# A change to a kernel

A Trainium2 kernel in Tile. Each change is traced through the code before it is run; then its result is given, and at the end why.

## The inputs

From the reference program:

~~~python
kernel_name = 'mk_gnn_resnorm_d2_gnn_r8_4ca959'
~~~

The reference program's inputs, by name, type and shape:

~~~text
x: float32 [1250, 512]
src: int32 [40000]
dst: int32 [40000]
edge_attr_64: float32 [40000, 64]
L0_gnn_ln1_g: float32 [512]
L0_gnn_ln1_b: float32 [512]
L0_gnn_Wl: float32 [512, 512]
L0_gnn_Wr: float32 [512, 512]
L0_gnn_att: float32 [8, 64]
L0_gnn_gat_bias: float32 [512]
L0_gnn_ln2_g: float32 [512]
L0_gnn_ln2_b: float32 [512]
L0_gnn_W1: float32 [512, 2048]
L0_gnn_b1: float32 [2048]
L0_gnn_W2: float32 [2048, 512]
L0_gnn_b2: float32 [512]
L1_gnn_W_e: float32 [64, 512]
L1_gnn_b_e: float32 [512]
L1_gnn_W1: float32 [512, 1024]
L1_gnn_b1: float32 [1024]
L1_gnn_g1: float32 [1024]
L1_gnn_beta1: float32 [1024]
L1_gnn_W2: float32 [1024, 512]
L1_gnn_b2: float32 [512]
L1_gnn_g2: float32 [512]
L1_gnn_beta2: float32 [512]
L1_gnn_eps: float32 []
~~~

## The kernel

This version passes the check below. Parts that the changes do not touch are left out, as marked.

~~~python
from contextlib import ExitStack
import concourse.bass as bass
import concourse.tile as tile
from concourse import mybir
from concourse._compat import with_exitstack
F32 = mybir.dt.float32
BF16 = mybir.dt.bfloat16
I32 = mybir.dt.int32
AF = mybir.ActivationFunctionType
OP = mybir.AluOpType
AX = mybir.AxisListType
PSUM = bass.MemoryType.PSUM
DRAM = bass.MemoryType.DRAM
P = 128
N = 1250
D = 512
HEADS = 8
CH = D // HEADS
E = 40000
ED = 64
FF = 4 * D
KD = D // P
NB = 10
PN = [128] * 9 + [98]
# ... lines 25 to 32 left out
BIG = 1e30
# ... lines 34 to 36 left out
def general_path(ctx, tc, x, src, dst, edge_attr, ln1_g, ln1_b, Wl, Wr, att, gat_bias,
# ... lines 38 to 41 left out
    def after(ins, others, why):
        for o in others:
            tc.add_manual_dep(ins.ins, o.ins.name, sync_dep, reason=why)
# ... lines 45 to 48 left out
        tc.declare_no_dep(s.ins, group=group, reason="rows are unique")
# ... lines 50 to 52 left out
    def gather(rows, table, idx):
        return nc.gpsimd.indirect_dma_start(
            out=rows, out_offset=None, in_=table,
            in_offset=bass.IndirectOffsetOnAxis(ap=idx, axis=0))
    dram = ctx.enter_context(tc.tile_pool(name="dram", bufs=1, space=DRAM))
    xl_t = dram.tile([N, D], F32, name="xl_t")
# ... lines 59 to 62 left out
    xb_t = dram.tile([N, D], F32, name="xb_t")
    agg_t = dram.tile([N, D], F32, name="agg_t")
    aggc_t = dram.tile([NT, D], F32, name="aggc_t")
    const = ctx.enter_context(tc.tile_pool(name="const", bufs=1))
# ... lines 67 to 69 left out
    def row(ap, n, name, pool=const):
        t = pool.tile([P, n], F32, name=name)
        nc.sync.dma_start(t, bass.AP(tensor=ap.tensor, offset=ap.offset, ap=[[0, P], [1, n]]))
        return t
    jp = const.tile([P, P], I32, name="jp")
    nc.gpsimd.iota(jp, pattern=[[1, P]], base=0, channel_multiplier=-1)
    ident = const.tile([P, P], F32, name="ident")
    nc.vector.tensor_scalar(ident, jp, 0.0, None, op0=OP.is_equal)
# ... lines 78 to 80 left out
    nc.vector.tensor_scalar(lower, jp, 0.0, None, op0=OP.is_lt)
    upper = const.tile([P, P], F32, name="upper")
    nc.vector.tensor_scalar(upper, jp, 0.0, None, op0=OP.is_gt)
    shift = const.tile([P, P], F32, name="shift")
    nc.vector.tensor_scalar(shift, jp, 1.0, None, op0=OP.is_equal)
    ones = const.tile([P, 1], F32, name="ones")
    nc.vector.memset(ones, 1.0)
    ln_eps = const.tile([P, 1], F32, name="ln_eps")
# ... lines 89 to 93 left out
    first = const.tile([P, 3], F32, name="first")
# ... lines 95 to 99 left out
    be_b = row(b_e, D, "be_b")
    eps1 = row(eps, 1, "eps1")
    nc.vector.tensor_scalar(eps1, eps1, 1.0, None, op0=OP.add)
    cols = const.tile([P, 52], F32, name="cols")
    with tc.tile_pool(name="colsp", bufs=1) as cp, tc.tile_pool(name="colsq", bufs=1, space=PSUM) as cq:
        rows = cp.tile([52, P], F32, name="rows")
        at = 0
# ... lines 107 to 109 left out
        pt = cq.tile([P, 52], F32, name="pt")
# ... lines 111 to 114 left out
    def row_stats(pool, mv, b, t):
        st = pool.tile([P, 6], F32, name="st", bufs=3)
# ... lines 117 to 119 left out
        nc.scalar.activation(rs, var, AF.Sqrt, bias=ln_eps)
        nc.vector.reciprocal(rs, rs)
    with tc.tile_pool(name="fillp", bufs=1) as fp:
# ... lines 123 to 134 left out
    with ExitStack() as s1:
        wp = s1.enter_context(tc.tile_pool(name="wp", bufs=1))
        np_ = s1.enter_context(tc.tile_pool(name="np", bufs=2))
        nq = s1.enter_context(tc.tile_pool(name="nq", bufs=1, space=PSUM))
        wl = wp.tile([P, KD, D], F32, name="wl")
        nc.sync.dma_start(wl, Wl.rearrange("(k p) d -> p k d", p=P))
        wr = wp.tile([P, KD, D], F32, name="wr")
        nc.sync.dma_start(wr, Wr.rearrange("(k p) d -> p k d", p=P))
# ... lines 143 to 149 stand in the diff
        s_i = sp.tile([EP, ET], I32, name="s_i")
        nc.sync.dma_start(s_i, src.rearrange("(p t) -> p t", p=EP))
        d_f = sp.tile([EP, ET], F32, name="d_f")
        nc.vector.tensor_copy(d_f, d_i)
        hi_i = sp.tile([EP, ET], I32, name="hi_i")
        nc.vector.tensor_scalar(hi_i, d_i, LOB, None, op0=OP.arith_shift_right)
        lo_i = sp.tile([EP, ET], I32, name="lo_i")
# ... lines 157 to 195 left out
                    same = sw.tile([EP, EP], BF16, name="same")
# ... lines 197 to 216 left out
        mv = np_.tile([P, NB, 2], F32, name="mv", bufs=1)
# ... lines 218 to 220 left out
        rs = np_.tile([P, NB], F32, name="rs", bufs=1)
# ... lines 222 to 229 left out
            pt = nq.tile([P, KD, P], F32, name="pt1")
            for k in range(KD):
                nc.tensor.transpose(pt[:, k, :pn], h[:pn, k * P:(k + 1) * P], ident[:pn, :pn])
            hT = np_.tile([P, KD, P], F32, name="hT")
            nc.scalar.copy(hT[:, :, :pn], pt[:, :, :pn])
            for w, table in ((wl, xl_t), (wr, xr_t)):
                pm = nq.tile([P, D], F32, name="pm")
                for k in range(KD):
                    nc.tensor.matmul(pm[:pn], hT[:, k, :pn], w[:, k, :], start=(k == 0), stop=(k == KD - 1))
                o = np_.tile([P, D], F32, name="xo", bufs=3)
# ... lines 240 to 246 left out
    G = 8
# ... lines 248 to 251 left out
        ep = s2.enter_context(tc.tile_pool(name="ep", bufs=2))
# ... lines 253 to 276 left out
            pb = psum.tile([P, 4, P], F32, name="pb")
# ... lines 278 to 290 left out
                xr = ep.tile([P, 4, D], F32, name="xr", bufs=3)
# ... lines 292 to 301 left out
            pd = eq.tile([G * HEADS, P], F32, name="pd", tag="ptr")
# ... lines 303 to 357 left out
    x1 = ffx.tile([P, NB, D], F32, name="x1")
    mv = ffx.tile([P, NB, 2], F32, name="mv3")
# ... lines 360 to 392 left out
        begin = mp.tile([1, NT], F32, name="begin")
# ... lines 394 to 419 left out
            pa = mq.tile([P, D], F32, name="pa")
# ... lines 421 to 437 left out
            den = mw.tile([P, 2, HEADS], F32, name="den")
            nc.vector.tensor_mul(den[:pn, 0, :], w[:pn, 0, :], tb[:pn, D:D + HEADS])
            nc.vector.tensor_mul(den[:pn, 1, :], w[:pn, 1, :], sm[:pn, 0:HEADS])
            rd = mw.tile([P, HEADS], F32, name="rd")
# ... lines 442 to 460 left out
        rs = mp.tile([P, NB], F32, name="rs3")
        inverse_std(rs, mv[:, :, 1])
        mv2 = mp.tile([P, NB, 2], F32, name="mv4")
# ... lines 464 to 480 left out
                pu = hq.tile([P, 512], F32, name="pu", bufs=3)
# ... lines 482 to 488 left out
                py = hq.tile([P, D], F32, name="py")
# ... lines 490 to 503 left out
            xb = mw.tile([P, D], F32, name="xb")
# ... lines 505 to 507 left out
    vp = ctx.enter_context(tc.tile_pool(name="vp", bufs=1))
    v1 = vp.tile([P, KD, 2 * D], F32, name="v1")
    nc.sync.dma_start(v1, V1.rearrange("(k p) f -> p k f", p=P))
    v2 = vp.tile([P, 2 * KD, D], F32, name="v2")
# ... lines 512 to 516 left out
        we = fp.tile([P, D], F32, name="we", bufs=1)
# ... lines 518 to 521 left out
            ea = fp.tile([P, 4, ED], F32, name="ea")
# ... lines 523 to 552 left out
    with ExitStack() as s5:
        lp = s5.enter_context(tc.tile_pool(name="lp", bufs=1))
        lw = s5.enter_context(tc.tile_pool(name="lw", bufs=3))
        lq = s5.enter_context(tc.tile_pool(name="lq", bufs=2, space=PSUM))
# ... lines 557 to 560 left out
        hT = lp.tile([P, KD, N], F32, name="hT5")
# ... lines 562 to 578 left out
        def layer(src_t, nk, w, nf, bias, gain, beta, name):
            z = lp.tile([P, nf, N], F32, name=name)
            mv = lp.tile([P, nf, 2], F32, name=name + "mv")
            for f in range(nf):
                st = lw.tile([P, 3, 6], F32, name="st5")
# ... lines 584 to 602 left out
        mv = lp.tile([P, NB, 2], F32, name="mv6")
        nc.vector.memset(mv, 0.0)
        for b in range(NB):
# ... lines 606 to 609 left out
            xv = x_sb[:pn, b, :]
            nc.vector.tensor_add(xv, xv, pt[:pn])
            row_stats(lw, mv, b, xv)
        rs = lp.tile([P, NB], F32, name="rs6")
        inverse_std(rs, mv[:, :, 1])
        for b in range(NB):
            pn = PN[b]
            o = lw.tile([P, D], F32, name="o6")
# ... lines 618 to 630 stand in the diff
def parts(k, most):
    n = -(-k // most)
    cut = [k * i // n for i in range(n + 1)]
    return [(a, b - a) for a, b in zip(cut, cut[1:])]
@with_exitstack
def gnn_kernel(ctx, tc, x, src, dst, edge_attr, ln1_g, ln1_b, Wl, Wr, att, gat_bias,
               ln2_g, ln2_b, W1, b1, W2, b2, W_e, b_e, V1, c1, g1, beta1, V2, c2, g2, beta2,
# ... lines 638 to 640 left out
    no_sync = mybir.DependencyInfo(mybir.DependencyClass.NoSync, mybir.DependencyReason.DATA)
    def after(ins, others, why):
        for o in others:
            tc.add_manual_dep(ins.ins, o.ins.name, sync_dep, reason=why)
# ... lines 645 to 648 left out
        tc.declare_no_dep(s.ins, group=group, reason="rows are unique")
        tc.add_to_no_dep_group(group, s.ins)
        return s
    def gather(rows, table, idx):
        return nc.gpsimd.indirect_dma_start(
            out=rows, out_offset=None, in_=table,
            in_offset=bass.IndirectOffsetOnAxis(ap=idx, axis=0))
    dram = ctx.enter_context(tc.tile_pool(name="dram", bufs=1, space=DRAM))
    xl_t = dram.tile([N + 1, XW], F32, name="xl_t")
    hn_t = dram.tile([N, D], F32, name="hn_t")
    xx_t = dram.tile([N, 2 * D], F32, name="xx_t")
    tab_t = dram.tile([NP, 4], F32, name="tab_t")
    const = ctx.enter_context(tc.tile_pool(name="const", bufs=1))
    def row(ap, n, name, pool=const):
        t = pool.tile([P, n], F32, name=name)
        nc.sync.dma_start(t, bass.AP(tensor=ap.tensor, offset=ap.offset, ap=[[0, P], [1, n]]))
        return t
    jp = const.tile([P, P], I32, name="jp")
    nc.gpsimd.iota(jp, pattern=[[1, P]], base=0, channel_multiplier=-1)
    ident = const.tile([P, P], F32, name="ident")
    nc.vector.tensor_scalar(ident, jp, 0.0, None, op0=OP.is_equal)
    ones = const.tile([P, P], F32, name="ones")
    nc.vector.memset(ones, 1.0)
    ln_eps = const.tile([P, 1], F32, name="ln_eps")
    nc.vector.memset(ln_eps, LN_EPS)
    def inverse_std(rs, var):
        nc.scalar.activation(rs, var, AF.Sqrt, bias=ln_eps[:rs.shape[0]])
        nc.vector.reciprocal(rs, rs)
    def row_stats(pool, mv, t):
        st = pool.tile([P, 6], F32, name="st", bufs=3)
        n = t.shape[0]
        nc.vector.bn_stats(st[:n], t)
        nc.vector.bn_aggr(mv, st[:n])
    v_i = const.tile([P, NB], I32, name="v_i")
    v_c = const.tile([P, NB], I32, name="v_c")
    w_i = const.tile([P, NB], I32, name="w_i")
# ... lines 685 to 690 stand in the diff
        kq = s0.enter_context(tc.tile_pool(name="kq", bufs=1, space=PSUM))
        d_i = kp.tile([EP, ET], I32, name="d_i")
        nc.sync.dma_start(d_i, dst.rearrange("(p t) -> p t", p=EP))
        d2_i = kp.tile([EP, ET], I32, name="d2_i")
        nc.vector.memset(d2_i, float(1 << 20))
# ... lines 696 to 700 left out
        wl = kp.tile([P, KD, D + HEADS], F32, name="wl")
        nc.sync.dma_start(wl[:, :, 0:D], Wl.rearrange("(k p) d -> p k d", p=P))
        att_b = row(att, D, "att_b", kp)
        rows = kp.tile([68, P], F32, name="rows")
        at = 0
        for v, n in ((b1, 16), (c1, 8), (g1, 8), (beta1, 8), (c2, 4), (g2, 4), (beta2, 4),
# ... lines 707 to 712 stand in the diff
            hp = s1.enter_context(tc.tile_pool(name="hp", bufs=1))
            lo_i = hp.tile([EP, ET], I32, name="lo_i")
            hi_i = hp.tile([EP, ET], I32, name="hi_i")
            nc.vector.tensor_scalar(hi_i, d_i, LOB, None, op0=OP.arith_shift_right)
            nc.vector.tensor_scalar(lo_i, d_i, LO - 1, None, op0=OP.bitwise_and)
# ... lines 718 to 730 left out
            pt = kq.tile([P, 68], F32, name="pt", tag="s")
# ... lines 732 to 745 left out
        lw = s0.enter_context(tc.tile_pool(name="lw", bufs=2))
        lq = s0.enter_context(tc.tile_pool(name="lq", bufs=2, space=PSUM))
# ... lines 748 to 751 left out
        mv = lw.tile([P, NB, 2], F32, name="mv", bufs=1)
# ... lines 753 to 755 left out
        rs = lw.tile([P, NB], F32, name="rs", bufs=1)
# ... lines 757 to 763 left out
        def project():
            hT = kp.tile([P, KD, N], F32, name="hT")
            zero = kp.tile([1, HEADS, CX], F32, name="zero")
            nc.vector.memset(zero, 0.0)
            nc.vector.memset(zero[:, :, CH:], -BIG)
            nc.sync.dma_start(xl_t[N:N + 1, :], zero.rearrange("p h c -> p (h c)"))
            for n0, nn in NCH:
                blocks = range(n0 // P, (n0 + nn + P - 1) // P)
                for k in range(KD):
                    pt = lq.tile([P, 512], F32, name="pt1")
                    for b in blocks:
                        pn = PN[b]
                        nc.tensor.transpose(pt[:, b * P - n0:b * P - n0 + pn], hn[:pn, b, k * P:(k + 1) * P],
                                            ident[:pn, :pn])
                    nc.scalar.activation(hT[:, k, n0:n0 + nn], pt[:, :nn], AF.Identity,
                                         scale=cols[:, 52 + k:53 + k], bias=cols[:, 56 + k:57 + k])
                for b in blocks:
                    pn = PN[b]
                    ns = slice(b * P, b * P + pn)
                    o = lw.tile([P, HEADS, CX], F32, name="xo", bufs=3)
                    pm = lq.tile([P, D], F32, name="pm", bufs=1)
                    ps = lq.tile([P, HEADS], F32, name="ps", bufs=1)
# ... lines 786 to 795 stand in the diff
            for j in range(2):
                nc.tensor.matmul(pl[32 * q:32 * q + 32, j, :], cv[:, j, :], hsel[:, q, :], start=True, stop=True)
        rec = kp.tile([P, NB, 4], F32, name="rec")
        nc.vector.memset(rec, 0.0)
        nc.vector.tensor_copy(rec[:, :, 0:2], pl.rearrange("p j b -> p b j"))
        nid = kp.tile([P, NB], F32, name="nid")
# ... lines 802 to 821 left out
        puts = [scatter(tab_t, rank_i[:, b:b + 1], rec[:, b, :], NP - 1, "tab") for b in range(NB)]
        xx = kp.tile([P, NB, D], F32, name="xx")
        for j, (o, vec) in enumerate(((xx, gatb_b), (x_sb, b2_b))):
            for b0, b1_ in ((0, 3), (3, 6), (6, 9), (9, 10)):
                pn = PN[b0]
                nc.vector.tensor_tensor(o[:pn, b0:b1_, :], x_sb[:pn, b0:b1_, :],
                                        vec[:pn, None, :].to_broadcast([pn, b1_ - b0, D]), op=OP.add)
            cs = slice(j * D, j * D + D)
            nc.sync.dma_start(xx_t[0:1152, cs].rearrange("(b p) d -> p b d", p=P), o[:, 0:9, :])
            nc.sync.dma_start(xx_t[1152:N, cs], o[:PN[9], 9, :])
# ... lines 832 to 837 stand in the diff
        first = kp.tile([P, NB], F32, name="first")
# ... lines 839 to 845 stand in the diff
        s_n = kp.tile([P, KS], I32, name="s_n")
        src_v = src.rearrange("(e o) -> e o", o=1)
        for b in range(NB):
            gather(s_n[:, KO[b]:KO[b] + KB[b]], src_v, w_i[:, b:b + 1])
        kk = kp.tile([P, KS], F32, name="kk")
# ... lines 851 to 854 left out
        for b in range(NB):
            ks = slice(KO[b], KO[b] + KB[b])
            nc.vector.tensor_scalar(kk[:, ks], kk[:, ks], skip[:, b:b + 1], None, op0=OP.subtract)
            nc.vector.tensor_scalar(ok[:, ks], kk[:, ks], 0.0, None, op0=OP.is_ge)
            nc.vector.scalar_tensor_tensor(ok[:, ks], kk[:, ks], so[:, b, 1:2], ok[:, ks], op0=OP.is_lt, op1=OP.mult)
        s_f = kp.tile([P, KS], F32, name="s_f")
# ... lines 861 to 907 stand in the diff
        V, A, T, G = (inorder(e) for e in (nc.vector, nc.scalar, nc.tensor, nc.gpsimd))
        def get(rows, table, idx):
            return G.indirect_dma_start(out=rows, out_offset=None, in_=table,
# ... lines 911 to 918 stand in the diff
        V.memset(none, -NEG)
# ... lines 920 to 931 stand in the diff
        def load_ffn(ins):
            for k in range(KD):
                after(nc.sync.dma_start(w1[:, k, :], W1[k * P:(k + 1) * P, :]), [ins], "behind the first gathers")
# ... lines 935 to 986 stand in the diff
                    A.activation(uT, pu, AF.Gelu, bias=cols[:, f:f + 1])
                    uTs.append(uT)
# ... lines 989 to 1023 stand in the diff
            for j in range(cn):
                at = KO[g["b"]] + g["k0"] + c0 + j
# ... lines 1026 to 1031 stand in the diff
                            zn.rearrange("p n (h c) -> p (n h) c", c=CX), axis=AX.X, op=OP.add)
            g["xg"].append(xg)
        def softmax(g):
            n, S, blk = g["n"], g["S"], g["blk"]
            m_old = blk["m"]
            m = sp.tile([P, HEADS], F32, name="m")
            V.tensor_reduce(m, S[:, :n, :].rearrange("p n h -> p h n"), axis=AX.X, op=OP.max)
            V.tensor_tensor(m, m, m_old, op=OP.max)
            V.tensor_copy(S[:, n, :], m_old)
            blk["m"] = m
            g["w"] = w = sp.tile([P, GN + 1, HEADS], F32, name="w")
# ... lines 1043 to 1078 stand in the diff
                blk["den"] = gd
                blk["acc"] = bp.tile([P, D], F32, name="acc", bufs=2)
                ins = A.copy(blk["acc"], pacc)
                if g["b"] == ORDER[0]:
                    load_ffn(ins)
                return
            acc = blk["acc"]
            den = sp.tile([P, HEADS], F32, name="den")
            V.tensor_mul(den, blk["den"], r)
            V.tensor_add(den, den, gd)
            blk["den"] = den
            if not g["last"]:
                V.tensor_mul(heads(acc), heads(acc), r[:, :, None].to_broadcast([P, HEADS, CH]))
                V.tensor_add(acc, acc, pacc)
                return
            rd = sp.tile([P, 2, HEADS], F32, name="rd")
            V.tensor_scalar(rd[:, 0, :], den, 1e-16, None, op0=OP.add)
# ... lines 1096 to 1160 stand in the diff
        lw = s2.enter_context(tc.tile_pool(name="lw2", bufs=2))
        lq = s2.enter_context(tc.tile_pool(name="lq2", bufs=1, space=PSUM))
        def dense(pz, src_t, nk, w, f, i):
            n0, nn = NCH[i]
            for k in range(nk):
                nc.tensor.matmul(pz[:, :nn], w[:, k, f * P:(f + 1) * P], src_t[:, k, n0:n0 + nn],
                                 start=(k == 0), stop=(k == nk - 1))
        def first_dense(i):
            n0, nn = NCH[i]
            for f in range(2 * KD):
                pz = lq.tile([P, 512], F32, name="pz")
                dense(pz, hT, KD, v1, f, i)
                nc.scalar.activation(z1[:, f, n0:n0 + nn], pz[:, :nn], AF.Identity, bias=cols[:, 16 + f:17 + f])
                nc.vector.bn_stats(st1[:, f, i, :], z1[:, f, n0:n0 + nn])
# ... lines 1175 to 1194 stand in the diff
                    wd = min(2, cn - j) * ED
                    nc.tensor.transpose(pt[:wd, j // 2, :], ea[:, (c0 + j) * ED:(c0 + j) * ED + wd], ident)
                full = cn // 2
                if full:
                    nc.scalar.copy(eaT[:, :full, :], pt[:, :full, :])
                if cn % 2:
                    nc.scalar.copy(eaT[:ED, full, :], pt[:ED, full, :])
                return eaT
            def edges(b, at0, cn, eaT, pd):
                for d0 in range(0, cn, 4):
                    dn = min(4, cn - d0)
                    xs = xp_.tile([P, 4, D], F32, name="xs")
                    for j in range(dn):
                        at = at0 + d0 + j
                        gather(xs[:, j, :], xb_t, src_i[:, at:at + 1])
                    for j in range(0, dn, 2):
# ... lines 1211 to 1216 left out
                        xv = xs[:, j:j + m, :]
# ... lines 1218 to 1220 left out
            def finish(b, pd):
                h = ep.tile([P, D], F32, name="h5", bufs=1)
                nc.vector.scalar_tensor_tensor(h, x_out[:, b, :], eps1, pd[:, 0, :], op0=OP.mult, op1=OP.add)
                nc.vector.tensor_add(h, h, pd[:, 1, :])
                pn = PN[b]
                pt = hq.tile([P, KD, P], F32, name="pt6", tag="pt5")
# ... lines 1227 to 1248 stand in the diff
                        at += 1
            for _ in work:
                pass
        lp = s2.enter_context(tc.tile_pool(name="lp", bufs=1))
        tq = s2.enter_context(tc.tile_pool(name="tq", bufs=5, space=PSUM))
        def batch_norm(st, f0, f1, g0, nf):
# ... lines 1255 to 1269 left out
        st2 = lp.tile([P, KD, 3, 6], F32, name="st2")
# ... lines 1271 to 1303 left out
        mv = lp.tile([P, NB, 2], F32, name="mv6")
# ... lines 1305 to 1307 left out
        rs = lp.tile([P, NB], F32, name="rs6")
# ... lines 1309 to 1348 left out
~~~

## The check

Each version is built for the chip and then run in the instruction-level simulator with its race detector on. The run must end, and the outputs must be finite and agree with the reference within bounds. A version can fail by a data race, a semaphore race, a deadlock, NaN or inf, wrong values, a read of memory that it has not written, or a refusal by the build. The simulator fills memory that was never written with NaN and refuses most reads of bytes that still belong to an earlier tile. Tile gives a tile its slot at its first write; tiles of one tag take their slots in the order in which the code first writes them, while other ready work may be reordered; a deadlock over slots is found when the kernel is built.

## Change 1, to the kernel above

~~~diff
--- before.py
+++ after.py
@@ -143,7 +143,7 @@
         ln1g_b = row(ln1_g, D, "ln1g_b", wp)
         ln1b_b = row(ln1_b, D, "ln1b_b", wp)
         sp = s1.enter_context(tc.tile_pool(name="sp", bufs=1))
-        sw = s1.enter_context(tc.tile_pool(name="sw", bufs=2))
+        sw = s1.enter_context(tc.tile_pool(name="sw", bufs=1))
         sq = s1.enter_context(tc.tile_pool(name="sq", bufs=2, space=PSUM))
         d_i = sp.tile([EP, ET], I32, name="d_i")
         nc.sync.dma_start(d_i, dst.rearrange("(p t) -> p t", p=EP))
@@ -618,13 +618,15 @@
             nc.vector.tensor_scalar(o[:pn], x_sb[:pn, b, :], mv[:pn, b, 0:1], rs[:pn, b:b + 1],
                                     op0=OP.subtract, op1=OP.mult)
             nc.sync.dma_start(out[b * P:b * P + pn, :], o[:pn])
-KB = [56, 40, 37, 35, 33, 32, 31, 29, 27, 25]
+KB = [44, 40, 37, 35, 33, 32, 31, 29, 27, 25]
 KO = [sum(KB[:b]) for b in range(NB)]
 KS = sum(KB)
 NP = NB * P
+V0 = PN[NB - 1]
+VN = P - V0
 CX = CH + 1
 XW = HEADS * CX
-CN, GB = 5, 6
+CN, GB = 5, 7
 GN = 20
 ORDER = range(NB - 1, -1, -1)
 NEG = 1e38
@@ -685,6 +687,7 @@
     src_i = const.tile([P, KS], I32, name="src_i")
     flag = const.tile([1, 1], I32, name="flag")
     cols = const.tile([P, 68], F32, name="cols")
+    wr = const.tile([P, KD, D], F32, name="wr")
     ncols = const.tile([P, 2 * KD], F32, name="ncols")
     with ExitStack() as s0:
         kp = s0.enter_context(tc.tile_pool(name="kp", bufs=1))
@@ -707,6 +710,7 @@
                      (ln1_g, 4), (ln1_b, 4), (ln2_g, 4), (ln2_b, 4)):
             nc.sync.dma_start(rows[at:at + n, :], v.rearrange("(k p) -> k p", p=P))
             at += n
+        nc.sync.dma_start(wr, Wr.rearrange("(k p) d -> p k d", p=P))
         gatb_b = row(gat_bias, D, "gatb_b", kp)
         b2_b = row(b2, D, "b2_b", kp)
         with ExitStack() as s1:
@@ -786,10 +790,11 @@
                     for k in range(KD):
                         nc.tensor.matmul(pm[:pn], hT[:, k, ns], wl[:, k, 0:D], start=(k == 0), stop=(k == KD - 1))
                     for k in range(KD):
-                        nc.tensor.matmul(ps[:pn], hT[:, k, ns], wl[:, k, D:], start=(k == 0), stop=(k == KD - 1))
+                        ins = nc.tensor.matmul(ps[:pn], hT[:, k, ns], wl[:, k, D:], start=(k == 0), stop=(k == KD - 1))
                     nc.scalar.copy(o[:pn, :, 0:CH], pm[:pn].rearrange("p (h c) -> p h c", c=CH))
                     nc.scalar.copy(o[:pn, :, CH], ps[:pn])
-                    nc.sync.dma_start(xl_t[ns, :], o[:pn].rearrange("p h c -> p (h c)"))
+                    nc.scalar.dma_start(xl_t[ns, :], o[:pn].rearrange("p h c -> p (h c)"))
+            return ins
         pl = kq.tile([P, 2, NB], F32, name="pl", tag="s")
         hsel = ident[0:HI, 0:HI].rearrange("p (b q) -> p q b", q=4)
         for q in range(4):
@@ -832,6 +837,30 @@
         so = kp.tile([P, NB, 4], F32, name="so")
         ld = nc.sync.dma_start(so, tab_t.rearrange("(b p) w -> p b w", p=P))
         after(ld, puts, "all nodes are placed")
+        sv = kp.tile([P, 4], F32, name="sv")
+        nc.vector.memset(sv, 0.0)
+        ld = nc.sync.dma_start(sv[V0:P, :], tab_t[0:VN, :])
+        after(ld, puts, "all nodes are placed")
+        free = kp.tile([P, 1], F32, name="free")
+        nc.vector.tensor_scalar(free, jp[:, 0:1], float(-V0), None, op0=OP.is_le)
+        held = kp.tile([P, 1], F32, name="held")
+        nc.vector.tensor_scalar(held, free, -1.0, 1.0, op0=OP.mult, op1=OP.add)
+        past = kp.tile([P, 1], F32, name="past")
+        nc.vector.tensor_scalar(past, free, float(KB[0]), None, op0=OP.mult)
+        most = kp.tile([P, NB], F32, name="most")
+        for b in range(NB):
+            nc.vector.memset(most[:, b:b + 1], float(KB[b]))
+        nc.vector.tensor_scalar(most[:, 0:1], jp[:, 0:1], float(-VN), float(KB[NB - 1]), op0=OP.is_gt, op1=OP.mult)
+        nc.vector.tensor_scalar(most[:, 0:1], most[:, 0:1], float(KB[0]), None, op0=OP.add)
+        sl = so[:, NB - 1, :]
+        full = kp.tile([P, NB], F32, name="full")
+        nc.vector.tensor_tensor(full, so[:, :, 1], most, op=OP.is_gt)
+        nc.vector.tensor_copy(v_i, so[:, :, 2])
+        nc.vector.scalar_tensor_tensor(sl[:, 0:1], sl[:, 0:1], held, past, op0=OP.mult, op1=OP.add)
+        nc.vector.tensor_add(sl[:, 0:1], sl[:, 0:1], sv[:, 0:1])
+        nc.vector.tensor_sub(past, sv[:, 1:2], past)
+        nc.vector.scalar_tensor_tensor(sl[:, 1:2], past, 0.0, sl[:, 1:2], op0=OP.max, op1=OP.add)
+        nc.vector.scalar_tensor_tensor(sl[:, 2:3], sl[:, 2:3], held, sv[:, 2:3], op0=OP.mult, op1=OP.add)
         kb = kp.tile([P, NB], F32, name="kb")
         for b in range(NB):
             nc.vector.memset(kb[:, b:b + 1], float(KB[b]))
@@ -839,7 +868,6 @@
         nc.vector.tensor_scalar(first, kb, -1.0, float(E), op0=OP.mult, op1=OP.add)
         nc.vector.tensor_tensor(first, first, so[:, :, 0], op=OP.min)
         nc.vector.tensor_copy(w_i, first)
-        nc.vector.tensor_copy(v_i, so[:, :, 2])
         nc.vector.tensor_scalar(v_c, so[:, :, 2], float(N - 1), None, op0=OP.min)
         skip = kp.tile([P, NB], F32, name="skip")
         nc.vector.tensor_sub(skip, so[:, :, 0], first)
@@ -861,47 +889,52 @@
         nc.vector.tensor_scalar(s_f, s_n, float(-N), None, op0=OP.add)
         nc.vector.tensor_mul(s_f, s_f, ok)
         nc.vector.tensor_scalar(src_i, s_f, float(N), None, op0=OP.add)
+        end = project()
         bad = kp.tile([P, 2], F32, name="bad")
         nc.vector.memset(bad, 0.0)
         d_f = kp.tile([EP, ET], F32, name="d_f")
         nc.vector.tensor_tensor(d_f, d_i, d2_i, op=OP.is_gt)
         nc.vector.tensor_reduce(bad[:EP, 0:1], d_f, axis=AX.X, op=OP.add)
-        nc.vector.tensor_tensor(kb, so[:, :, 1], kb, op=OP.is_gt)
-        nc.vector.tensor_reduce(bad[:, 1:2], kb, axis=AX.X, op=OP.add)
+        nc.vector.tensor_reduce(bad[:, 1:2], full, axis=AX.X, op=OP.add)
         pb = kq.tile([1, 2], F32, name="pb", tag="s")
-        nc.tensor.matmul(pb, ones[:, 0:1], bad, start=True, stop=True)
+        ins = nc.tensor.matmul(pb, ones[:, 0:1], bad, start=True, stop=True)
+        tc.add_manual_dep(ins.ins, end.ins.name, no_sync, reason="PE is not held up for the flag")
         bad1 = kp.tile([1, 1], F32, name="bad1")
         nc.vector.tensor_reduce(bad1, pb, axis=AX.X, op=OP.max)
         nc.vector.tensor_scalar(flag, bad1, 1.0, None, op0=OP.min)
-        project()
     def short_path():
         with ExitStack() as sa:
             fast = sa.enter_context(tc.tile_pool(name="fast", bufs=1))
             fdram = sa.enter_context(tc.tile_pool(name="fdram", bufs=1, space=DRAM))
             xb_t = fdram.tile([N + 1, D], F32, name="xb_t")
-            x_out = fast.tile([P, NB, D], F32, name="x_out")
-            be_b = row(b_e, D, "be_b", fast)
+            xo_t = fdram.tile([NP, D], F32, name="xo_t")
             eps1 = row(eps, 1, "eps1", fast)
             nc.vector.tensor_scalar(eps1, eps1, 1.0, None, op0=OP.add)
+            back = fast.tile([P, P], F32, name="back")
+            nc.vector.tensor_scalar(back, jp, float(-V0), None, op0=OP.is_equal)
+            lone = fast.tile([P, 1], F32, name="lone")
+            nc.vector.tensor_scalar(lone, jp[:, 0:1], float(-VN), -0.1 * BIG, op0=OP.is_le, op1=OP.mult)
+            s2 = sa.enter_context(ExitStack())
+            early = {}
             with ExitStack() as s1:
-                attention(s1, xb_t, x_out, be_b)
-            with ExitStack() as s2:
-                second(s2, xb_t, x_out, eps1)
-    def attention(s1, xb_t, x_out, be_b):
+                attention(s1, xb_t, xo_t, back, lone, lambda: begin(s2, early))
+            second(s2, early, xb_t, xo_t, eps1, back)
+    def attention(s1, xb_t, xo_t, back, lone, follow):
+        sg = s1.enter_context(ExitStack())
+        gp = sg.enter_context(tc.tile_pool(name="gp", bufs=GB, side="right"))
         ap = s1.enter_context(tc.tile_pool(name="ap", bufs=1))
-        gp = s1.enter_context(tc.tile_pool(name="gp", bufs=GB))
         sp = s1.enter_context(tc.tile_pool(name="sp", bufs=3))
         bp = s1.enter_context(tc.tile_pool(name="bp", bufs=1))
         aq = s1.enter_context(tc.tile_pool(name="aq", bufs=1, space=PSUM))
-        last = {}
+        latest = {}
         def inorder(engine):
             class Kept:
                 def __getattr__(self, name):
                     def call(*args, **kw):
                         ins = getattr(engine, name)(*args, **kw)
-                        if engine in last:
-                            tc.add_manual_dep(ins.ins, last[engine].ins.name, no_sync, reason="order of the program")
-                        last[engine] = ins
+                        if engine in latest:
+                            tc.add_manual_dep(ins.ins, latest[engine].ins.name, no_sync, reason="order of the program")
+                        latest[engine] = ins
                         return ins
                     return call
             return Kept()
@@ -911,8 +944,6 @@
                                         in_offset=bass.IndirectOffsetOnAxis(ap=idx, axis=0))
         def heads(t):
             return t.rearrange("p (h c) -> p h c", c=CH)
-        wr = ap.tile([P, KD, D], F32, name="wr")
-        nc.sync.dma_start(wr, Wr.rearrange("(k p) d -> p k d", p=P))
         att_b = bp.tile([P, D], F32, name="att_b", tag="t")
         nc.sync.dma_start(att_b, bass.AP(tensor=att.tensor, offset=att.offset, ap=[[0, P], [1, D]]))
         none = ap.tile([1, D], F32, name="none")
@@ -920,12 +951,10 @@
         nc.sync.dma_start(xb_t[N:N + 1, :], none)
         low = ap.tile([P, HEADS], F32, name="low")
         V.memset(low, -0.1 * BIG)
+        be_b = row(b_e, D, "be_b", ap)
         w1 = ap.tile([P, KD, FF], F32, name="w1")
         w2 = ap.tile([P, FF // P, D], F32, name="w2")
-        nxr = aq.tile([P, 2, 512], F32, name="nxr").rearrange("p a b -> p (a b)")[:, 0:XW]
         patt = aq.tile([P, 2, 512], F32, name="patt").rearrange("p a b -> p (a b)")[:, 0:XW]
-        nxr3 = nxr.rearrange("p (h c) -> p h c", c=CX)
-        V.memset(nxr3[:, :, CH:], -NEG)
         patt3 = patt.rearrange("p (h c) -> p h c", c=CX)
         V.memset(patt3[:, :, CH:], 1.0)
         A.mul(patt3[:, :, 0:CH], heads(att_b), 0.8)
@@ -935,52 +964,58 @@
             for f in range(0, FF // P, 4):
                 after(nc.sync.dma_start(w2[:, f:f + 4, :], W2[f * P:(f + 4) * P, :].rearrange("(f p) d -> p f d", p=P)),
                       [ins], "behind the first gathers")
-        def rows_of(b):
-            xn = bp.tile([P, D], F32, name="xn")
-            get(xn, hn_t, v_c[:, b:b + 1])
-            xx = bp.tile([P, 2 * D], F32, name="xx", bufs=3)
-            get(xx, xx_t, v_c[:, b:b + 1])
-            return dict(b=b, xn=xn, xx=xx)
+        def normed_of(b):
+            blk = dict(b=b, xn=bp.tile([P, D], F32, name="xn"))
+            get(blk["xn"], hn_t, v_c[:, b:b + 1])
+            return blk
+        def rows_of(blk):
+            blk["xx"] = bp.tile([P, 2 * D], F32, name="xx", bufs=3)
+            get(blk["xx"], xx_t, v_c[:, blk["b"]:blk["b"] + 1])
         def xr_of(blk):
-            pt = aq.tile([P, KD, P], F32, name="pt1", tag="pu", bufs=2)
+            pt = aq.tile([P, KD, P], F32, name="pt1", tag="pu", bufs=3)
             for k in range(KD):
                 T.transpose(pt[:, k, :], blk["xn"][:, k * P:(k + 1) * P], ident)
-            xT = bp.tile([P, KD, P], F32, name="xT")
+            xT = bp.tile([P, KD, P], F32, name="xT", tag="t")
             for k in range(KD):
                 A.activation(xT[:, k, :], pt[:, k, :], AF.Identity,
                              scale=ncols[:, k:k + 1], bias=ncols[:, KD + k:KD + k + 1])
-            pm = aq.tile([P, D], F32, name="pm", tag="pu", bufs=2)
+            pm = aq.tile([P, D], F32, name="pm", tag="pu", bufs=3)
             for k in range(KD):
                 T.matmul(pm, xT[:, k, :], wr[:, k, :], start=(k == 0), stop=(k == KD - 1))
-            blk["xr"] = bp.tile([P, D], F32, name="xr")
-            A.copy(blk["xr"], pm)
+            blk["nxr"] = nxr = bp.tile([P, HEADS, CX], F32, name="nxr", bufs=2)
+            A.copy(nxr[:, :, 0:CH], heads(pm))
+            V.memset(nxr[:, :, CH:], -NEG)
+        late, done, going, tails, held = [], [], [], [], []
+        def norm(t, o):
+            mv = sp.tile([P, 2], F32, name="mv2")
+            st = sp.tile([P, 6], F32, name="st2")
+            V.bn_stats(st, t)
+            V.bn_aggr(mv, st)
+            rs = sp.tile([P, 2], F32, name="rs")
+            A.activation(rs[:, 0:1], mv[:, 1:2], AF.Sqrt, bias=ln_eps)
+            yield True
+            V.reciprocal(rs[:, 0:1], rs[:, 0:1])
+            V.scalar_tensor_tensor(rs[:, 1:2], mv[:, 0:1], -1.0, rs[:, 0:1], op0=OP.mult, op1=OP.mult)
+            A.activation(o, t, AF.Identity, scale=rs[:, 0:1], bias=rs[:, 1:2])
         def ffn(blk):
-            b, x1 = blk["b"], blk["acc"]
-            def norm(t, o):
-                mv = sp.tile([P, 2], F32, name="mv2")
-                st = sp.tile([P, 6], F32, name="st2")
-                V.bn_stats(st, t)
-                V.bn_aggr(mv, st)
-                rs = sp.tile([P, 1], F32, name="rs")
-                A.activation(rs, mv[:, 1:2], AF.Sqrt, bias=ln_eps)
-                yield True
-                V.reciprocal(rs, rs)
-                V.tensor_scalar(o, t, mv[:, 0:1], rs, op0=OP.subtract, op1=OP.mult)
             h = bp.tile([P, D], F32, name="h", bufs=2)
-            yield from norm(x1, h)
-            pt = aq.tile([P, KD, P], F32, name="pt2", tag="pu", bufs=2)
+            yield from norm(blk["acc"], h)
+            y = blk["xx"][:, D:]
+            V.tensor_add(y, y, blk["acc"])
+            held.pop(0)
+            pt = aq.tile([P, KD, P], F32, name="pt2", tag="pu", bufs=3)
             for k in range(KD):
                 T.transpose(pt[:, k, :], h[:, k * P:(k + 1) * P], ident)
             hT = bp.tile([P, KD, P], F32, name="hT")
             for k in range(KD):
                 A.activation(hT[:, k, :], pt[:, k, :], AF.Identity,
                              scale=cols[:, 60 + k:61 + k], bias=cols[:, 64 + k:65 + k])
-            py = aq.tile([P, D], F32, name="py")
+            py = aq.tile([P, D], F32, name="py", bufs=2)
             nf = FF // P
             uTs = []
             for f in range(nf + 2):
                 if f < nf:
-                    pu = aq.tile([P, P], F32, name="pu", tag="pu", bufs=2)
+                    pu = aq.tile([P, P], F32, name="pu", tag="pu", bufs=3)
                     for k in range(KD):
                         T.matmul(pu, w1[:, k, f * P:(f + 1) * P], hT[:, k, :], start=(k == 0), stop=(k == KD - 1))
                     uT = bp.tile([P, P], F32, name="uT", bufs=4)
@@ -989,35 +1024,47 @@
                 if f >= 2:
                     T.matmul(py, uTs[f - 2], w2[:, f - 2, :], start=(f == 2), stop=(f == nf + 1))
                 yield False
-            y = blk["xx"][:, D:]
-            V.tensor_add(y, y, x1)
-            held.pop(0)
+            tails.append(end_of(blk["b"], y, py))
+        def end_of(b, y, py):
+            for _ in range(2):
+                yield True
+            V.tensor_add(y, y, py)
+            xo = bp.tile([P, D], F32, name="xo")
+            yield from norm(y, xo)
+            nc.sync.dma_start(xo_t[b * P:(b + 1) * P, :], xo)
             yield True
-            V.tensor_add(y, y, py)
-            yield from norm(y, x_out[:, b, :])
             xb = bp.tile([P, D], F32, name="xb", tag="h", bufs=2)
-            V.tensor_add(xb, x_out[:, b, :], be_b)
-            late.append((b, xb))
-        def flush():
-            while late:
-                b, xb = late.pop(0)
-                s = G.indirect_dma_start(
-                    out=xb_t, out_offset=bass.IndirectOffsetOnAxis(ap=v_i[:, b:b + 1], axis=0),
-                    in_=xb, in_offset=None, bounds_check=N - 1, oob_is_err=False)
-                tc.declare_no_dep(s.ins, group="xb", reason="rows are unique")
-                tc.add_to_no_dep_group("xb", s.ins)
-        late, done, going, held = [], [], [], []
+            V.tensor_add(xb, xo, be_b)
+            yield True
+            s = G.indirect_dma_start(
+                out=xb_t, out_offset=bass.IndirectOffsetOnAxis(ap=v_i[:, b:b + 1], axis=0),
+                in_=xb, in_offset=None, bounds_check=N - 1, oob_is_err=False)
+            tc.declare_no_dep(s.ins, group="xb", reason="rows are unique")
+            tc.add_to_no_dep_group("xb", s.ins)
         def advance(parts_):
             for _ in range(parts_):
                 if not going and done:
                     going.append(ffn(done.pop(0)))
                 if not going:
                     return
-                try:
-                    if next(going[0]):
-                        return
-                except StopIteration:
+                if next(going[0], None) is None:
                     going.pop()
+                elif not going:
+                    return
+        def point(parts_):
+            for t in list(tails):
+                if next(t, None) is None:
+                    tails.remove(t)
+            for _ in range(parts_):
+                if not going and done:
+                    going.append(ffn(done.pop(0)))
+                if not going:
+                    return
+                got = next(going[0], None)
+                if got is None:
+                    going.pop()
+                elif got:
+                    return
         def scores(g, c):
             c0, cn = g["cuts"][c]
             xg = gp.tile([P, CN, XW], F32, name="xg")
@@ -1026,6 +1073,7 @@
                 get(xg[:, j, :], xl_t, src_i[:, at:at + 1])
             z = ap.tile([P, CN, XW], F32, name="z")
             zn = z[:, :cn, :]
+            nxr = g["blk"]["nxr"].rearrange("p h c -> p (h c)")
             V.tensor_tensor(zn, xg[:, :cn, :], nxr[:, None, :].to_broadcast([P, cn, XW]), op=OP.max)
             V.tensor_tensor(zn, zn, patt[:, None, :].to_broadcast([P, cn, XW]), op=OP.mult)
             V.tensor_reduce(g["S"][:, c0:c0 + cn, :].rearrange("p n h -> p (n h)"),
@@ -1043,36 +1091,37 @@
             V.tensor_tensor(S[:, :n + 1, :], S[:, :n + 1, :], m[:, None, :].to_broadcast([P, n + 1, HEADS]),
                             op=OP.subtract)
             A.activation(w[:, :n + 1, :], S[:, :n + 1, :], AF.Exp)
-        def by_act(g, j):
+        def row_of(g, j):
             c = [i for i, (c0, cn) in enumerate(g["cuts"]) if c0 <= j < c0 + cn][0]
-            xg = g["xg"][c]
-            for h in range(HEADS):
-                xv = xg[:, j - g["cuts"][c][0], h * CX:h * CX + CH]
-                A.activation(xv, xv, AF.Copy, scale=g["w"][:, j, h:h + 1])
-        def add_up(g, j, c):
-            xv = g["xg"][c][:, j - g["cuts"][c][0], :].rearrange("p (h c) -> p h c", c=CX)[:, :, 0:CH]
-            T.matmul(g["pacc"].rearrange("p (h c) -> p h c", c=CH), ident, xv, start=(j == 0), stop=(j == g["n"] - 1))
+            return g["xg"][c][:, j - g["cuts"][c][0], :].rearrange("p (h c) -> p h c", c=CX)[:, :, 0:CH]
+        def add_up(g, j):
+            T.matmul(heads(g["pacc"]), ident, row_of(g, j), start=(j == 0), stop=(j == g["n"] - 1))
         def weigh(g):
-            w, n = g["w"], g["n"]
+            w, n, na = g["w"], g["n"], g["act"]
             g["gd"] = gd = sp.tile([P, HEADS], F32, name="gd")
             V.tensor_reduce(gd, w[:, :n, :].rearrange("p n h -> p h n"), axis=AX.X, op=OP.add)
             g["pacc"] = aq.tile([P, D], F32, name="pacc")
-            mine = n - g["act"]
             for c, (c0, cn) in enumerate(g["cuts"]):
-                k = min(cn, mine - c0)
+                a = max(c0, na)
+                k = c0 + cn - a
                 if k > 0:
-                    xv = g["xg"][c][:, :k, :].rearrange("p n (h c) -> p n h c", c=CX)[:, :, :, 0:CH]
-                    V.tensor_mul(xv, xv, w[:, c0:c0 + k, :, None].to_broadcast([P, k, HEADS, CH]))
-                for j in range(c0, c0 + cn):
-                    if j >= mine:
-                        if j >= mine + 2:
-                            by_act(g, j)
-                        if (j - mine) % 2:
-                            advance(1)
-                    add_up(g, j, c)
+                    xv = g["xg"][c][:, a - c0:cn, :].rearrange("p n (h c) -> p n h c", c=CX)[:, :, :, 0:CH]
+                    V.tensor_mul(xv, xv, w[:, a:a + k, :, None].to_broadcast([P, k, HEADS, CH]))
+            for j in range(na):
+                xv = row_of(g, j)
+                for h in range(HEADS):
+                    A.activation(xv[:, h, :], xv[:, h, :], AF.Copy, scale=w[:, j, h:h + 1])
+                if j % 2:
+                    advance(1)
+                    add_up(g, j - 1)
+                    add_up(g, j)
+                elif j == na - 1:
+                    add_up(g, j)
+            for j in range(na, n):
+                add_up(g, j)
         def merge(g):
             blk, r, gd, pacc = g["blk"], g["w"][:, g["n"], :], g["gd"], g["pacc"]
-            if g["first"]:
+            if "acc" not in blk:
                 while len(held) > 1:
                     advance(1)
                 held.append(blk)
@@ -1096,65 +1145,104 @@
             V.reciprocal(rd[:, 0, :], rd[:, 0, :])
             V.tensor_mul(rd[:, 1, :], rd[:, 0, :], r)
             t = bp.tile([P, D], F32, name="t")
-            V.tensor_mul(heads(acc), heads(acc), rd[:, 1, :, None].to_broadcast([P, HEADS, CH]))
-            V.tensor_mul(heads(t), heads(pacc), rd[:, 0, :, None].to_broadcast([P, HEADS, CH]))
-            V.tensor_add(acc, acc, blk["xx"][:, 0:D])
-            V.tensor_add(acc, acc, t)
+            if g["b"] == NB - 1:
+                V.tensor_mul(heads(acc), heads(acc), r[:, :, None].to_broadcast([P, HEADS, CH]))
+                V.tensor_add(acc, acc, pacc)
+                pa = aq.tile([P, D], F32, name="pa", tag="pu", bufs=3)
+                T.matmul(pa, back, acc, start=True, stop=True)
+                pd = aq.tile([P, 2, HEADS], F32, name="pd", tag="pu", bufs=3)
+                T.matmul(pd[:, 0, :], back, den, start=True, stop=True)
+                T.matmul(pd[:, 1, :], back, blk["m"], start=True, stop=True)
+                over["acc"] = ap.tile([P, D], F32, name="oacc")
+                A.copy(over["acc"], pa)
+                over["den"] = ap.tile([P, HEADS], F32, name="oden")
+                A.copy(over["den"], pd[:, 0, :])
+                over["m"] = ap.tile([P, HEADS], F32, name="om")
+                A.activation(over["m"], pd[:, 1, :], AF.Identity, bias=lone)
+                V.tensor_mul(heads(t), heads(acc), rd[:, 0, :, None].to_broadcast([P, HEADS, CH]))
+                V.tensor_add(acc, t, blk["xx"][:, 0:D])
+            else:
+                V.tensor_mul(heads(acc), heads(acc), rd[:, 1, :, None].to_broadcast([P, HEADS, CH]))
+                V.tensor_mul(heads(t), heads(pacc), rd[:, 0, :, None].to_broadcast([P, HEADS, CH]))
+                V.tensor_add(acc, acc, blk["xx"][:, 0:D])
+                V.tensor_add(acc, acc, t)
             done.append(blk)
+        over = {}
         groups = []
         for b in ORDER:
             cuts = parts(KB[b], GN)
             for k0, n in cuts:
                 groups.append(dict(b=b, k0=k0, n=n, first=(k0 == 0), last=(k0 + n == KB[b]), cuts=parts(n, CN),
-                                   act=n * 3 // 10, xg=[]))
-        blk = rows_of(ORDER[0])
+                                   act=n // 2, xg=[]))
+        groups[0]["cuts"] = [(0, 2)] + [(2 + a, k) for a, k in parts(groups[0]["n"] - 2, CN)]
+        groups[-1]["act"] = groups[-1]["n"] // 4
+        blk = normed_of(ORDER[0])
         xr_of(blk)
-        A.copy(nxr3[:, :, 0:CH], heads(blk["xr"]))
         weighing = merging = ahead = None
         for i, g in enumerate(groups):
             if g["first"]:
                 if i:
                     blk = ahead
                 blk["m"] = low
+                if g["b"] == 0:
+                    while len(held) > 1:
+                        advance(1)
+                    held.append(blk)
+                    blk.update(over)
             g["blk"] = blk
             g["S"] = sp.tile([P, GN + 1, HEADS], F32, name="S")
             for c in range(len(g["cuts"])):
                 scores(g, c)
                 if c == 0:
-                    if g["last"] and i + 1 < len(groups):
-                        ahead = rows_of(groups[i + 1]["b"])
-                    advance(3)
                     if merging:
                         merge(merging)
                     if weighing:
                         weigh(weighing)
                     merging = weighing
-                    flush()
+                    if i == 0:
+                        rows_of(blk)
+                    if g["last"] and i + 1 < len(groups):
+                        ahead = normed_of(groups[i + 1]["b"])
+                        rows_of(ahead)
                 if c == 1 and ahead and g["last"]:
                     xr_of(ahead)
-                advance(3)
-            if g["last"] and ahead:
-                A.copy(nxr3[:, :, 0:CH], heads(ahead["xr"]))
+                point(3)
             softmax(g)
-            for j in range(g["n"] - g["act"], g["n"])[:2]:
-                by_act(g, j)
             weighing = g
         merge(merging)
         weigh(weighing)
+        sg.close()
+        follow()
         merge(weighing)
-        while going or done:
-            advance(1)
-        flush()
-    def second(s2, xb_t, x_out, eps1):
-        vp = s2.enter_context(tc.tile_pool(name="vp", bufs=1))
-        v1 = vp.tile([P, KD, 2 * D], F32, name="v1")
-        nc.sync.dma_start(v1, V1.rearrange("(k p) f -> p k f", p=P))
-        v2 = vp.tile([P, 2 * KD, D], F32, name="v2")
-        nc.sync.dma_start(v2, V2.rearrange("(k p) d -> p k d", p=P))
-        we = vp.tile([P, 2, D], F32, name="we")
-        nc.vector.memset(we, 0.0)
+        while going or done or tails:
+            point(1)
+    def begin(s2, early):
+        er = s2.enter_context(tc.tile_pool(name="er", bufs=1, side="right"))
+        early["ep"] = ep = s2.enter_context(tc.tile_pool(name="ep", bufs=2, side="right"))
+        early["we"] = we = er.tile([P, 2, D], F32, name="we")
+        nc.gpsimd.memset(we, 0.0)
         nc.sync.dma_start(we[0:ED, 0, :], W_e)
         nc.sync.dma_start(we[ED:P, 1, :], W_e)
+        early["features"] = [features_of(ep, *u) for u in spans[:2]]
+        early["v1"] = v1 = er.tile([P, KD, 2 * D], F32, name="v1")
+        nc.sync.dma_start(v1, V1.rearrange("(k p) f -> p k f", p=P))
+        early["v2"] = v2 = er.tile([P, 2 * KD, D], F32, name="v2")
+        nc.sync.dma_start(v2, V2.rearrange("(k p) d -> p k d", p=P))
+    spans = [(b, e0, en) for b in (NB - 1, *range(NB - 1)) for e0, en in parts(KB[b], 28)]
+    def features_of(ep, b, e0, en):
+        wx = w_i[:, b:b + 1]
+        if e0:
+            wx = ep.tile([P, 1], I32, name="wx")
+            nc.vector.tensor_scalar(wx, w_i[:, b:b + 1], float(e0), None, op0=OP.add)
+        ea = ep.tile([P, 28 * ED], F32, name="ea", bufs=3)
+        gather(ea[:, :en * ED], edge_attr, wx)
+        return ea
+    def second(s2, early, xb_t, xo_t, eps1, back):
+        vp = s2.enter_context(tc.tile_pool(name="vp", bufs=1))
+        v1, v2, we, ep = (early[k] for k in ("v1", "v2", "we", "ep"))
+        x_out = vp.tile([P, NB, D], F32, name="x_out")
+        for b in (NB - 1, *range(NB - 1)):
+            nc.sync.dma_start(x_out[:, b, :], xo_t[b * P:(b + 1) * P, :])
         hT = vp.tile([P, KD, N], F32, name="hT5")
         z1 = vp.tile([P, 2 * KD, N], F32, name="z1")
         st1 = vp.tile([P, 2 * KD, 3, 6], F32, name="st1")
@@ -1175,20 +1263,16 @@
                 yield
         with ExitStack() as s3:
             xp_ = s3.enter_context(tc.tile_pool(name="xsp", bufs=5))
-            ep = s3.enter_context(tc.tile_pool(name="ep", bufs=2))
             eq = s3.enter_context(tc.tile_pool(name="eq", bufs=2, space=PSUM))
             hq = s3.enter_context(tc.tile_pool(name="hq", bufs=1, space=PSUM))
-            pend = {}
+            pend = {u: ea for u, ea in zip(spans, early["features"])}
             def turn(b, e0, en, c0, cn):
+                at = spans.index((b, e0, en))
                 if c0 == 0:
-                    wx = w_i[:, b:b + 1]
-                    if e0:
-                        wx = ep.tile([P, 1], I32, name="wx")
-                        nc.vector.tensor_scalar(wx, w_i[:, b:b + 1], float(e0), None, op0=OP.add)
-                    ea = ep.tile([P, 28 * ED], F32, name="ea", bufs=3)
-                    gather(ea[:, :en * ED], edge_attr, wx)
-                    pend["ea"] = ea
-                ea = pend["ea"]
+                    for u in spans[at:at + 2]:
+                        if u not in pend:
+                            pend[u] = features_of(ep, *u)
+                ea = pend[b, e0, en]
                 pt = hq.tile([P, KD, P], F32, name="pt5")
                 eaT = ep.tile([P, KD, P], F32, name="eaT")
                 for j in range(0, cn, 2):
@@ -1227,22 +1311,29 @@
                 for k in range(KD):
                     nc.tensor.transpose(pt[:, k, :], h[:, k * P:(k + 1) * P], ident)
                 nc.scalar.copy(hT[:, :, b * P:b * P + pn], pt[:, :, :pn])
-            units = [(b, e0, en, c0, min(8, en - c0)) for b in range(NB) for e0, en in parts(KB[b], 28)
-                     for c0 in range(0, en, 8)]
+            units = [(b, e0, en, c0, min(8, en - c0)) for b, e0, en in spans for c0 in range(0, en, 8)]
             work, at = None, 0
             eaT = turn(*units[0])
             for n, (b, e0, en, c0, cn) in enumerate(units):
                 if e0 == 0 and c0 == 0:
                     pd = hq.tile([P, 2, D], F32, name="pd")
-                    nc.vector.memset(pd, 0.0)
+                    if b == 0:
+                        nc.tensor.matmul(pd[:, 0, :], back, h9, start=True, stop=True)
+                        nc.vector.memset(pd[:, 1, :], 0.0)
+                    else:
+                        nc.vector.memset(pd, 0.0)
                 ahead = turn(*units[n + 1]) if n + 1 < len(units) else None
                 for _ in edges(b, KO[b] + e0 + c0, cn, eaT, pd):
                     if work is not None and next(work, 0) == 0:
                         work = None
                 eaT = ahead
                 if e0 + c0 + cn == KB[b]:
+                    if b == NB - 1:
+                        h9 = ep.tile([P, D], F32, name="h9", bufs=1)
+                        nc.vector.tensor_copy(h9, pd[:, 0, :])
+                        nc.vector.tensor_add(h9, h9, pd[:, 1, :])
                     finish(b, pd)
-                    if b in (3, 7, 9):
+                    if b in (3, 7, 8):
                         for _ in work or ():
                             pass
                         work = first_dense(at)
~~~

### Trace

1. Hunks in order.
- `sw` bufs 2 to 1 (general path).
- `KB[0]` 56 to 44; `V0`=98, `VN`=30; `GB` 7.
- `wr` moves to `const`.
- `project` stores on the scalar queue, returns `ins`, and is called earlier; the `pb` matmul gets a NoSync edge.
- New `sv`, `free`, `held`, `past`, `most`, `full`; `so[:, 9]` is edited in place.
- `x_out` goes through DRAM `xo_t`; new `back`, `lone`; `gp`, `er`, `ep` use `side="right"`.
- `nxr` moves from PSUM to SBUF, bufs 2; `pu` bufs 3; `py` bufs 2; `xT` joins tag "t".
- `ffn` splits into `ffn` and `end_of`; `advance` is rewritten; `point` is new.
- `weigh`, `merge` and the group loop are reordered; `over` carries block 9 overflow into block 0.
- `begin` preloads; `spans` start at block 9; `pd` is seeded by a matmul for b=0; `h9` is new.

2. `sw`: one slot per tag that sets no `bufs` of its own. Its users (lines 157 to 216) are left out.

3. Overflow table. `jp[p,0]` = -p, so `free` is 1 for p≥98. `sv` is memset, then partitions 98..127 take `tab_t[0:30]`, ordered by `after(ld, puts)`. `most[:,0]` is 44+25=69 for p<30, otherwise 44. `full` and `v_i` read `so` before `sl` is edited. For p≥98, start = 44 + `sv[0]`, count = max(deg−44, 0) + old count, id = `sv[2]`. The old count of pad rows rests on lines 802 to 821, which are left out. `d_i`, `d2_i` and `bad` stay in `kp`, so moving `project()` opens no unwritten read.

4. PSUM in `attention`: `patt` 2, `pu` 3, `py` 2, `pacc` 1, total 8 banks. It fits exactly. `begin` opens no PSUM pool.

5. SBUF in `attention`, KiB per partition. `xg` is 5×520×4 = 10400 B, ×7 = 71.1. `ap`: w1 32, w2 32, z 10.2, none, be_b, oacc 6, together 80.2. `bp`: t 2, xn 2, xx 12, nxr 4.1, h 4, hT 2, uT 2, acc 4, xo 2, together 34.1. `sp` about 5, `const` about 11, `fast` 0.5. The total is about 202, some 6 under the roughly 208 usable. After `sg.close()`, `er` 36 and `ep` about 29 replace 71.

6. `back[p,j]` = (j−p == −98), so `matmul(pa, back, acc)` puts partition j+98 at j<30 and zero elsewhere. `lone` is −0.1·BIG for p≥30, so `over["m"]` there equals `low`. Empty slots get max(x, −NEG)·1 = −BIG and exp gives 0; `den` gets 1e-16 before the reciprocal, which keeps it finite.

7. Groups: b9 13,12 (i=0,1); b8 to b1 two each (i=2..17); b0 14,15,15 (i=18..20). `merge` handles group i−2 at group i. Block 9's last merge runs at i=3, long before `blk.update(over)` at i=18. For b=0 `"acc" in blk` holds, so the first merge rescales `over`. Is `load_ffn` still reached? Yes, at the merge of group 0.

8. Does `advance` overrun? It ignores True yields. In `weigh` it runs na/2 ≈ 3 to 5 times, in the last group once. In `merge` it runs only until `held.pop(0)`, which is now in step 2 of `ffn`. `ffn` has 19 yields plus the closing step. Budget per block: `point(3)` runs 3 or 4 times a group, so about 18 to 24 steps plus 6 to 10 `advance` steps per two groups, enough to finish an `ffn` within a block period.

9. Tag `acc`, bufs 2. Block 9 is allocated at i=2, block 8 at i=4, block 7 at i=6. `ffn(9)` starts in `weigh` at i=3 and reads `acc` for the last time in its second step, also at i=3. The `len(held) > 1` guard covers the rest, so the slot is released in program order.

10. Tag `xx`, bufs 3. xx(9) at i=0, xx(8) at i=1, xx(7) at i=3, xx(6) at i=5 c=0. xx(6) needs the slot of xx(9), whose last read is `A.activation(o, t, ...)` in the `norm` of `end_of`. Is that issued in time? At i=3, group b8 second has n=14 and cuts 4,5,5; `weigh(g2)` with n=13, na=6, advances 3, and 3 points give 9: 12 steps. At i=4 (b7, n=14, 3 chunks), `weigh(g3)` with na=7 advances 3: 15. Point c=0 reaches 18; point c=1 does 19 and 20, appending the tail. Point c=2 is tail step 1, a bare yield. At i=5 c=0, `rows_of(ahead)` issues `get(xx(6))` on G before `point`. The tail still needs step 2 (yield), step 3 (`V.tensor_add(y, y, py)`, bn_stats, Sqrt) and step 4 (reciprocal, final activation), at i=5 points c=0, c=1, c=2.

11. Follow it. `get(xx(6))` waits for the release of xx(9). `inorder` chains every later G instruction behind it, including the `xg` gathers of i=5 c=1. `scores(g5, 1)` puts `V.tensor_tensor(zn, xg...)` on V, which needs those gathers. Tail step 3 comes in the point after c=1, so its `V.tensor_add(y, y, py)` on xx(9) is chained behind that V instruction. The loop closes: gather xx(6) waits on xx(9) release, which waits on `tensor_add(y, y, py)`, which waits on scores c=1, which waits on `xg` gathers, which wait on gather xx(6).

12. Recheck of the count, since step 10 decides it. i=3: `merge(g1)` appends to `done`. `weigh` advances at j=1,3,5: step 1 (True), step 2 (f=0), step 3 (f=1). Step k yields f=k−2, so f=17 is step 19 and step 20 appends the tail. Group i=3 is b8 second: `parts(27,20)` gives 13,14; `parts(14,5)` gives 3 chunks, 12 steps. Group i=4: `parts(29,20)` gives 14,15; 3 chunks. `merge(g2)` finds `len(held)`=0 and does not advance. `weigh(g3)`: act=7, j=1,3,5, reaching 15. Points: 18, then 20, then tail step 1. `merging` at i: set to `weighing` at c=0, so i=1 weighs g0, i=2 merges g0, i=3 merges g1. The count stands. `rows_of` at i=1, 3, 5 plus i=0 makes xx(6) the fourth write of a three-slot tag, and `xx` has no other tag.

13. Remaining places, briefly. Tag "t" holds `att_b`, `xT`, `t` in turn, each read before the next write. The `pd` seed at b=0 uses `start=True` on bank 0; what adds onto it (within lines 1211 to 1220) is left out. `h9` is written at b=9, first in `spans`. `first_dense` at b=3,7,8 finds block 9 done.

14. Weighing. The `xx` slot cycle of step 11 follows from program order alone, holds on every schedule, and is found at build, ahead of any numerical matter in `second`. The SBUF total near 202 KiB is the rival, a possible refusal rather than a certain one. The forecast is a deadlock over the `xx` slots.

Verdict before the run: it deadlocks (chance of passing: 10 in 100).

### Result

The version deadlocked.

~~~text
DeadlockException: Deadlock detected!
Tile xx_2090 (needed by I-2093, InstDMACopy from kernel.py::934) is waiting for a slot of tag 'xx' (without tag= or offset=, a tile's tag is its name) of pool 'bp' (bufs=3); all of that tag's slots are held by xx_1128, xx_1266, xx_1617.
If the tiles on a line above must be live at the same time, raise bufs= for their tag or give some of them another tag.
  line 1436, in kernel: with _tile.TileContext(nc) as tc:
~~~

## Trying a fix

Step 11 found this cycle: xx_2090 is xx(6), fetched at i=5, while xx_1128, xx_1266 and xx_1617 are xx(9), xx(8) and xx(7). A repair must call `rows_of` after xx(9)'s last read is issued. Fetching in each block's own first group does so without a fourth slot.

~~~diff
--- before.py
+++ after.py
@@ -1200,9 +1200,8 @@
                         weigh(weighing)
                     merging = weighing
-                    if i == 0:
+                    if g["first"]:
                         rows_of(blk)
                     if g["last"] and i + 1 < len(groups):
                         ahead = normed_of(groups[i + 1]["b"])
-                        rows_of(ahead)
                 if c == 1 and ahead and g["last"]:
                     xr_of(ahead)
~~~

xx(6) now comes at i=6 c=0. The tail of block 9 issues its last `xx` read at the third point of i=5, so no cycle is left. Later blocks have as many points or more and keep the distance. Each `xx` is still fetched before its first use, three groups later. No space is added. The new `second` code, with lines left out, remains untested. Chance of passing: 77 in 100.

The patched version passed the check.

The passing run confirms that the patch cures the slot cycle; it was not run on a chip. It gives up part of an overlap: blocks 8 to 0 fetch `xx` one group later, while `normed_of` stays ahead. "A repair must call `rows_of` after" is too strong: by the count a fourth slot also breaks the cycle, though it adds 4 KiB per partition and was not run. "three groups later" fails for block 0, fetched at i=18 and first used in the merge after the loop.

## Why change 1 failed

A fourth `xx` tile needs one of `bufs=3` slots released, and `inorder` chains each engine in program order, so the last reader of the oldest tile must not sit behind work that needs the new tile's gather or one queued behind it.

Before the change, `rows_of` also ran ahead with `bufs=3`. There, by count, only the end of `norm` remained at i=5, and `advance(3)` issued it at c=0, ahead of any V work needing later gathers.

On a chip. The build stops while the instructions are being ordered, so no program exists and nothing reaches a chip.

The trace in hindsight. Steps 10 and 11 decided it, with the right tag, the fourth tile and the right cycle; the recount in step 12 holds.

Step 7 is false in "b9 13,12": `parts(25, 20)` gives 12, 13. The deciding count does not use it.

Steps 2, 3 and 13 rested on left-out lines. The patched version alters only where `rows_of` is called, so the SBUF total of step 5, the rival in step 14, fits, as do the 8 PSUM banks of step 4. The `pd` seed, the pad-row counts and `sw` with `bufs=1` raised no failure in its check, though no run tested them alone.

To carry over. When a change delays a tile's last reader, here by moving it into a generator with extra yields, recount at which loop point that reader is issued against the write of the tile that comes `bufs` places later in the tag. If engines are chained in program order, check whether the reader sits behind work that needs that write or instructions queued after it.
